# A change to a kernel

A Trainium2 kernel in Tile for eight cores. Each change is traced through the code before it is run; then its result is given, and at the end why.

## The inputs

From the reference program:

~~~python
kernel_name = 'mk_adj_preln_d1_adj_256_f98fdc'
def setup_float32(seed: int = 0):
    np.random.seed(seed)
    _w = jnp.asarray
    def _rec_inputs():
        import jax
        import jax.numpy as jnp
        _gk = jax.random.key(0)
        x = -0.0005207 + 1.001 * jax.random.normal(jax.random.fold_in(_gk, 1), (3327, 256), jnp.float32)
        _a = jax.random.bernoulli(jax.random.fold_in(_gk, 2), 0.00120228, (3327, 3327))
        _a = jnp.logical_or(_a, jnp.eye(3327, dtype=bool))
        _af = _a.astype(jnp.float32)
        _af = _af * jax.random.uniform(jax.random.fold_in(_gk, 3), (3327, 3327), jnp.float32, 0.05, 1)
        adj = _af
        return x, adj
    x, adj = _rec_inputs()
    def _L0_gnn_setup():
        import jax, jax.numpy as jnp
        import numpy as np
        D_IN = 256
        D_ATTN = 64
        STEPS = 2
        TOP_P = 0.9
        TAU = 1.0
        LN_EPS = 1e-05
        N_NODES = 8192
        def _top_p_attention(X, W1, W2, W3):
            q = X @ W1.T @ W2.T
            k = X @ W3.T
            logits = q @ k.T / TAU
            probs = jax.nn.softmax(logits, axis=-1)
            idx = jnp.argsort(-probs, axis=-1)
            sp = jnp.take_along_axis(probs, idx, axis=-1)
            cs = jnp.cumsum(sp, axis=-1)
            keep_sorted = cs - sp < TOP_P
            rows = jnp.arange(probs.shape[0])[:, None]
            mask = jnp.zeros(probs.shape, dtype=bool).at[rows, idx].set(keep_sorted)
            A = probs * mask
            return A / jnp.maximum(A.sum(-1, keepdims=True), 1e-12)
        key = jax.random.key(0)
        ks = jax.random.split(key, 8)
        N, d, da, steps = (N_NODES, D_IN, D_ATTN, STEPS)
        X = jax.random.normal(ks[0], (N, d), dtype=jnp.float32)
        S = jax.random.uniform(ks[1], (N, N), dtype=jnp.float32)
        W1 = jax.random.normal(ks[2], (da, d), dtype=jnp.float32) / np.sqrt(d)
        W2 = jax.random.normal(ks[3], (da, da), dtype=jnp.float32) / np.sqrt(da)
        W3 = jax.random.normal(ks[4], (da, d), dtype=jnp.float32) / np.sqrt(d)
        U1 = jax.random.normal(ks[5], (steps, d, d), dtype=jnp.float32) / np.sqrt(d)
        U2 = jax.random.normal(ks[6], (steps, d, d), dtype=jnp.float32) / np.sqrt(d)
        ln_g = jnp.ones((d,), dtype=jnp.float32)
        ln_b = jnp.zeros((d,), dtype=jnp.float32)
        return {'X': X, 'S': S, 'W1': W1, 'W2': W2, 'W3': W3, 'U1': U1, 'U2': U2, 'ln_g': ln_g, 'ln_b': ln_b}
    _L0_gnn_all = _L0_gnn_setup()
    _L0_gnn_in = {k: v for k, v in _L0_gnn_all.items() if k in ('W1', 'W2', 'W3', 'U1', 'U2', 'ln_g', 'ln_b', )}
    del _L0_gnn_all
    return {
        "x": x,
        "adj": adj,
        "L0_gnn_W1": _L0_gnn_in["W1"],
        "L0_gnn_W2": _L0_gnn_in["W2"],
        "L0_gnn_W3": _L0_gnn_in["W3"],
        "L0_gnn_U1": _L0_gnn_in["U1"],
        "L0_gnn_U2": _L0_gnn_in["U2"],
        "L0_gnn_ln_g": _L0_gnn_in["ln_g"],
        "L0_gnn_ln_b": _L0_gnn_in["ln_b"],
    }
def setup_inputs():
    return {k: jnp.asarray(v).astype(jnp.bfloat16) for k, v in setup_float32(0).items()}
~~~

## The kernel

This version passes the check below.

~~~python
import concourse.bass as bass
from concourse import mybir
from concourse.masks import make_identity
F32 = mybir.dt.float32
BF = mybir.dt.bfloat16
U16 = mybir.dt.uint16
I32 = mybir.dt.int32
U32 = mybir.dt.uint32
ALU = mybir.AluOpType
ACT = mybir.ActivationFunctionType
AX = mybir.AxisListType
N = 3327
NP = 3328
R = 416
D = 256
NT = 26
LN2 = 0.6931472
GROUPS = [list(range(8))]
def input_shard_spec():
    return {}
def kernel(tc, ins, outs):
    nc = tc.nc
    x, adj, out = ins["x"], ins["adj"], outs[0]
    W1, W2, W3 = ins["L0_gnn_W1"], ins["L0_gnn_W2"], ins["L0_gnn_W3"]
    U1, U2 = ins["L0_gnn_U1"], ins["L0_gnn_U2"]
    lng, lnb = ins["L0_gnn_ln_g"], ins["L0_gnn_ln_b"]
    V, S, G, PE = nc.vector, nc.scalar, nc.gpsimd, nc.tensor
    pid = nc.sync.partition_id()
    row0 = pid * R
    last = (pid * R + (R - 1)) % N
    with (
        tc.sbuf_pool(name="c", bufs=1) as cp,
        tc.sbuf_pool(name="mk", bufs=4) as mkp,
        tc.psum_pool(name="pw", bufs=3) as pw,
        tc.psum_pool(name="pm", bufs=2) as pm,
    ):
        def T(shape, dt, name):
            return cp.tile(shape, dt, name=name)
        def W():
            return pw.tile([128, 1024], F32, name="w")
        def TP():
            return M()[:].bitcast(BF)
        def M():
            return pm.tile([128, 512], F32, name="m")
        identf = T([128, 128], F32, "identf")
        make_identity(nc, identf[:])
        ident = T([128, 128], BF, "ident")
        V.tensor_copy(ident[:], identf[:])
        onesb = T([128, 128], BF, "onesb")
        V.memset(onesb[:], 1.0)
        onesf = T([128, 128], F32, "onesf")
        V.memset(onesf[:], 1.0)
        Gm = T([128, 128], F32, "Gm")
        V.tensor_tensor(Gm[:, 0:32], identf[:, 0:32], identf[:, 32:64], ALU.add)
        V.tensor_tensor(Gm[:, 0:32], Gm[:, 0:32], identf[:, 64:96], ALU.add)
        V.tensor_tensor(Gm[:, 0:32], Gm[:, 0:32], identf[:, 96:128], ALU.add)
        for g in range(1, 4):
            V.tensor_copy(Gm[:, 32 * g : 32 * g + 32], Gm[:, 0:32])
        xo = T([128, 4, D], BF, "xo")
        V.memset(xo[:, 3, :], 0.0)
        nc.sync.dma_start(
            out=xo[:, 0:3, :],
            in_=x[bass.ds(row0, 384), :].rearrange("(s p) d -> p s d", p=128),
        )
        nc.sync.dma_start(out=xo[0:31, 3, :], in_=x[bass.ds(row0 + 384, 31), :])
        nc.sync.dma_start(out=xo[31:32, 3, :], in_=x[bass.ds(last, 1), :])
        w1 = T([64, D], BF, "w1")
        w2 = T([64, 64], BF, "w2")
        w3 = T([64, D], BF, "w3")
        S.dma_start(out=w1[:], in_=W1[:, :])
        S.dma_start(out=w2[:], in_=W2[:, :])
        S.dma_start(out=w3[:], in_=W3[:, :])
        adjr = T([128, 4, NP], BF, "adjr")
        V.memset(adjr[:, :, N:NP], 0.0)
        for s in range(3):
            nc.sync.dma_start(out=adjr[:, s, 0:N], in_=adj[bass.ds(row0 + 128 * s, 128), :])
        nc.sync.dma_start(out=adjr[0:31, 3, 0:N], in_=adj[bass.ds(row0 + 384, 31), :])
        nc.sync.dma_start(out=adjr[31:32, 3, 0:N], in_=adj[bass.ds(last, 1), :])
        ur = T([128, 4, 2, D], BF, "ur")
        for n in range(2):
            S.dma_start(out=ur[:, n], in_=U1[n].rearrange("(h p) d -> p h d", p=128))
            S.dma_start(out=ur[:, 2 + n], in_=U2[n].rearrange("(h p) d -> p h d", p=128))
        gb = T([128, 2, D], BF, "gb")
        S.dma_start(out=gb[:, 0, :], in_=lng[None, :].broadcast_to((128, D)))
        S.dma_start(out=gb[:, 1, :], in_=lnb[None, :].broadcast_to((128, D)))
        negh = T([128, 4], F32, "negh")
        V.memset(negh[:], -0.5)
        def stats(src):
            st = T([128, 4, 6], F32, "lnst")
            mv = T([128, 4, 2], F32, "lnmv")
            rstd = T([128, 4], F32, "lnrstd")
            for s in range(4):
                V.bn_stats(st[:, s, :], src[:, s, :])
            for s in range(4):
                V.bn_aggr(mv[:, s, :], st[:, s, :])
            V.tensor_scalar(rstd[:], mv[:, :, 1], 1e-5, None, ALU.add)
            G.tensor_tensor(rstd[:], rstd[:], negh[:], ALU.pow)
            return mv, rstd
        Xo = T([128, 4, D], BF, "Xo")
        nb = T([128, 4], F32, "nb")
        mv, rstd = stats(xo)
        V.scalar_tensor_tensor(nb[:], mv[:, :, 0], -1.0, rstd[:], ALU.mult, ALU.mult)
        for s in range(2):
            S.activation(Xo[:, s, :], xo[:, s, :], ACT.Relu, bias=nb[:, s : s + 1], scale=rstd[:, s : s + 1])
        for s in range(2, 4):
            V.tensor_scalar(
                Xo[:, s, :], xo[:, s, :], rstd[:, s : s + 1], nb[:, s : s + 1], ALU.mult, ALU.add
            )
            V.tensor_scalar(Xo[:, s, :], Xo[:, s, :], 0.0, None, ALU.max)
        WqT = T([128, 2, 64], BF, "WqT")
        W3T = T([128, 2, 64], BF, "W3T")
        w2T = T([64, 64], BF, "w2T")
        m = M()
        mb = m[:].bitcast(BF)
        PE.transpose(mb[0:64, 0:64], w2[:], ident[0:64, 0:64])
        V.tensor_copy(w2T[:], mb[0:64, 0:64])
        m = M()
        mb = m[:].bitcast(BF)
        for h in range(2):
            PE.transpose(mb[:, 64 * h : 64 * h + 64], w3[:, 128 * h : 128 * h + 128], ident[0:64, 0:64])
        V.tensor_copy(W3T[:], mb[:, 0:128].rearrange("p (h a) -> p h a", h=2))
        m = M()
        for h in range(2):
            PE.matmul(m[:, 64 * h : 64 * h + 64], w1[:, 128 * h : 128 * h + 128], w2T[:], start=True, stop=True)
        V.tensor_copy(WqT[:], m[:, 0:128].rearrange("p (h a) -> p h a", h=2))
        UT = T([128, 4, 2, D], BF, "UT")
        for n in range(4):
            mb = TP()
            for h in range(2):
                for o in range(2):
                    PE.transpose(
                        mb[:, 256 * h + 128 * o : 256 * h + 128 * o + 128],
                        ur[:, n, o, 128 * h : 128 * h + 128], ident[:],
                    )
            S.copy(UT[:, n].rearrange("p h o -> p (h o)"), mb[:, 0:512])
        XT = T([128, 2, R], BF, "XT")
        for h in range(2):
            m = M()
            mb = m[:].bitcast(BF)
            for s in range(4):
                P = 128 if s < 3 else 32
                PE.transpose(mb[:, 128 * s : 128 * s + P], Xo[0:P, s, 128 * h : 128 * h + 128], ident[0:P, 0:P])
            V.tensor_copy(XT[:, h, :], mb[:, 0:R])
        qm = T([128, 384], BF, "qm")
        qa = T([128, 512], BF, "qa")
        q4 = T([128, 640], BF, "q4")
        ka = T([128, NP], BF, "ka")
        sel = T([128, 1], BF, "sel")
        lz = T([128, 4, 65], BF, "lz")
        for z in (qm[64:128, :], qa[64:128, :], q4[:], sel[:], lz[:]):
            V.memset(z, 0.0)
        G.memset(ka[64:128, :], 0.0)
        G.memset(ka[64:65, :], 1.0)
        V.memset(sel[64:65, :], 1.0)
        G.memset(ka[96:97, N:NP], -30000.0)
        for z in (qm[96:97, :], qa[96:97, :]):
            V.memset(z, 1.0)
        for g in range(4):
            V.memset(q4[96:97, 160 * g : 160 * g + 32], 1.0)
        k_own = T([64, R], BF, "k_own")
        def project(aT):
            m = M()
            for h in range(2):
                PE.matmul(m[0:64, 0:R], W3T[:, h, :], aT[:, h, :], start=h == 0, stop=h == 1)
            V.tensor_copy(k_own[:], m[0:64, 0:R])
            gather_k()
            m = M()
            for h in range(2):
                PE.matmul(m[0:64, 0:R], WqT[:, h, :], aT[:, h, :], start=h == 0, stop=h == 1)
            V.tensor_copy(qm[0:64, :], m[0:64, 0:384])
            S.copy(qa[0:64, 0:R], m[0:64, 0:R])
            S.copy(
                qa[0:64, 416:512].rearrange("k (g c) -> k g c", g=3),
                m[0:64, 384:R].unsqueeze(1).broadcast_to((64, 3, 32)),
            )
            V.tensor_copy(
                q4[0:64].rearrange("k (g c) -> k g c", c=160)[:, :, 0:32],
                m[0:64, 384:R].unsqueeze(1).broadcast_to((64, 4, 32)),
            )
        def gather_rows(src, dst):
            with tc.collective(replica_groups=GROUPS, shared_outs=[dst[:]], sems=1) as cc:
                (sem,) = cc.sems
                n = cc.remote_dma_broadcast_einops(
                    dst[:, 0:24, :].rearrange("p (r s) f -> p r (s f)", r=8),
                    src[:, 0:3, :].rearrange("p s f -> p (s f)"),
                    remote_sem=sem, repeat="R p f -> S p R f",
                )
                n += cc.remote_dma_broadcast_einops(
                    dst[:, 24:26, :], src[0:32, 3, :],
                    remote_sem=sem, repeat="R (a b) f -> S (R a) b f", sizes={"a": 16, "b": 2},
                )
                cc.wait_inc(sem, n, acquire=[dst[:]])
        def gather_k():
            with tc.collective(replica_groups=GROUPS, shared_outs=[ka[0:64, :]], sems=1) as cc:
                (sem,) = cc.sems
                n = cc.remote_dma_broadcast_einops(
                    ka[0:64, :].rearrange("p (r c) -> p r c", r=8), k_own[:],
                    remote_sem=sem, repeat="R p f -> S p R f",
                )
                cc.wait_inc(sem, n, acquire=[ka[0:64, :]])
        def jcols(ap, rem, t):
            if t < 24:
                o = R * (t // 3) + 128 * (t % 3)
                return ap[:, o : o + 128]
            return rem[:, 128 * (t - 24) : 128 * (t - 24) + 128]
        def remainder(ap):
            return ap.rearrange("p (r c) -> p r c", r=8)[:, :, 384:R].rearrange("p r (a b) -> p b r a", b=2)
        Xall = T([128, NT, D], BF, "Xall")
        project(XT)
        gather_rows(Xo, Xall)
        CW = [832, NP, NP, NP]
        es = [T([128, CW[c]], BF, f"e{c}") for c in range(4)]
        eT = T([128, NT, R], BF, "eT")
        junk = T([128, NP], BF, "junk")
        junkA = T([128, NP], BF, "junkA")
        tq = T([128, 4, 2], U16, "tq")
        V.memset(tq[:], 0x8000)
        tqf = tq[:].rearrange("p s two -> p (s two)").bitcast(F32)
        tqb = tq[:].bitcast(BF)
        Tb = T([128, R], BF, "Tb")
        kx = T([128, 256], BF, "kx")
        kj = T([128, NT, 65], BF, "kj")
        V.memset(kj[:, :, 64:65], 1.0)
        Gb = T([64, 65], BF, "Gb")
        qq = T([64, 512], BF, "qq")
        def state(name, w=1):
            return T([128, 4, w] if w > 1 else [128, 4], F32, name)
        mx, negm, sx, ss = state("mx", 4), state("negm"), state("sx", 4), state("ss")
        tgt, tgti, mom = state("tgt"), state("tgti"), state("mom", 2)
        var, sd, ysl, mv2, g0, g1, g2 = [state(n) for n in ("var", "sd", "ysl", "mv2", "g0", "g1", "g2")]
        st = T([128, 2, 4, 2], F32, "st")
        cur = state("cur", 2)
        cm, nm = state("cm"), state("nm")
        wd, dy, fr = state("wd"), state("dy"), state("fr")
        fD, gA, sA, xA = state("fD"), T([128, 2], F32, "gA"), T([128, 2], F32, "sA"), T([128, 2], F32, "xA")
        tl, rk = state("tl"), state("rk")
        h16 = T([128, 4], F32, "h16")
        V.memset(h16[:], 0.5)
        nh4 = T([128, 4], F32, "nh4")
        V.memset(nh4[:], -0.5)
        def chunks(c):
            if c == 0:
                return [(0, 832)]
            return [(0, 1024), (1024, 1024), (2048, 1024), (3072, 256)]
        def logits(c, off, n):
            w = M() if n == 256 else W()
            if c:
                for b in range(0, n, 512):
                    nb = min(512, n - b)
                    PE.matmul(
                        w[:, b : b + nb], qm[:, 128 * c - 128 : 128 * c],
                        ka[:, off + b : off + b + nb], start=True, stop=True,
                    )
                return w[:, 0:n]
            for b in range(2):
                for g in range(4):
                    PE.matmul(
                        w[:, 512 * b : 512 * b + 416], q4[:, 128 * g : 128 * g + 128],
                        ka[:, 832 * g + 416 * b : 832 * g + 416 * b + 416],
                        start=g == 0, stop=g == 3,
                    )
            return w[:].rearrange("p (b c) -> p b c", b=2)[:, :, 0:416]
        def attention(K, early, late):
            V.memset(mx[:], -3.0e38)
            V.memset(sx[:], 0.0)
            V.memset(tl[:], 0.0)
            def chunkmax(c, i):
                v = logits(c, *chunks(c)[i])
                V.tensor_reduce(mx[:, c, i : i + 1], v, AX.X if c else AX.XY, ALU.max)
            def setmax(c):
                if c:
                    V.tensor_reduce(g0[:, c : c + 1], mx[:, c, :], AX.X, ALU.max)
                else:
                    V.tensor_copy(g0[:, 0:1], mx[:, 0, 0:1])
                V.tensor_scalar(lz[:, c, 64:65], g0[:, c : c + 1], -1.0, None, ALU.mult)
                if c:
                    V.tensor_copy(negm[:, c : c + 1], lz[:, c, 64:65])
                m = M()
                PE.matmul(m[0:65, 0:128], lz[:, c, :], ident[:], start=True, stop=True)
                if c:
                    V.tensor_copy(qa[64:65, 128 * c - 128 : 128 * c], m[64:65, 0:128])
                else:
                    V.tensor_reduce(
                        qa[64:65, 384:416], m[64:65, 0:128].rearrange("o (g r) -> o r g", g=4), AX.X, ALU.min
                    )
                    V.tensor_copy(
                        qa[64:65, 416:512].rearrange("k (g c) -> k g c", g=3),
                        qa[64:65, 384:416].unsqueeze(1).broadcast_to((1, 3, 32)),
                    )
                    m = M()
                    PE.matmul(m[:, 0:1], qa[:, 384:512], sel[:], start=True, stop=True)
                    V.tensor_copy(negm[:, 0:1], m[:, 0:1])
            def chunkexp(c, i):
                off, n = chunks(c)[i]
                v = logits(c, off, n)
                eo = es[c][:, off : off + n]
                if c == 0:
                    eo = eo.rearrange("p (b c) -> p b c", b=2)
                S.activation(eo, v, ACT.Exp, bias=negm[:, c : c + 1], accum_out=sx[:, c, i : i + 1])
            def gram():
                for u in range(2):
                    wb = TP()
                    for t in range(13):
                        o = 128 * (13 * u + t)
                        PE.transpose(wb[:, 64 * t : 64 * t + 64], ka[0:64, o : o + 128], ident[0:64, 0:64])
                    S.copy(kj[:, 13 * u : 13 * u + 13, 0:64], wb[:, 0:832].rearrange("p (t a) -> p t a", a=64))
                m = M()
                for t in range(NT):
                    PE.matmul(m[0:64, 0:65], kj[:, t, 0:64], kj[:, t, :], start=t == 0, stop=t == NT - 1)
                S.activation(Gb[:], m[0:64, 0:65], ACT.Copy, scale=1.0 / NP)
                m = M()
                PE.matmul(m[0:64, :], Gb[:, 0:64], qa[0:64, :], start=True, stop=True)
                V.tensor_tensor(qq[:], m[0:64, :], qa[0:64, :], ALU.mult)
                m = M()
                for c in range(4):
                    o = 128 * c - 128 if c else 384
                    PE.matmul(m[:, 2 * c : 2 * c + 1], qa[0:64, o : o + 128], Gb[:, 64:65], start=True, stop=True)
                    PE.matmul(m[:, 2 * c + 1 : 2 * c + 2], qq[:, o : o + 128], onesb[0:64, 0:1], start=True, stop=True)
                V.tensor_copy(mom[:].rearrange("p c k -> p (c k)"), m[:, 0:8])
                V.tensor_tensor(var[:], mom[:, :, 0], mom[:, :, 0], ALU.mult)
                V.tensor_tensor(var[:], mom[:, :, 1], var[:], ALU.subtract)
                V.tensor_scalar(var[:], var[:], 0.0025, None, ALU.max)
                G.tensor_tensor(sd[:], var[:], h16[:], ALU.pow)
                G.tensor_tensor(ysl[:], var[:], nh4[:], ALU.pow)
                G.tensor_scalar(sd[:], sd[:], 128 / LN2, None, ALU.mult)
            def group_sum(dst, part):
                m = M()
                mm = PE.matmul(m[:, 0:1], Gm[:], part, start=True, stop=True)
                V.tensor_copy(dst, m[:, 0:1])
                return mm
            def guess_ready(a, b):
                s = slice(a, b)
                V.tensor_tensor(g1[:, s], mom[:, s, 0], negm[:, s], ALU.add)
                V.scalar_tensor_tensor(g0[:, s], var[:, s], 0.5, g1[:, s], ALU.mult, ALU.add)
                V.tensor_scalar(g0[:, s], g0[:, s], 127 * LN2 + 8.10982, None, ALU.add)
                V.tensor_tensor(mv2[:, s], g1[:, s], var[:, s], ALU.add)
                V.tensor_scalar(mv2[:, s], mv2[:, s], 128 / LN2, 127.0 * 128, ALU.mult, ALU.add)
            def guess(a, b):
                s = slice(a, b)
                c = max(a, 1)
                V.tensor_reduce(ss[:, c:b], sx[:, c:b, :], AX.X, ALU.add)
                V.tensor_scalar(tgt[:, s], ss[:, s], 0.1, None, ALU.mult)
                V.scalar_tensor_tensor(
                    g2[:, s], tgt[:, s].bitcast(I32), LN2 / 2**23, g0[:, s], ALU.mult, ALU.subtract
                )
                V.tensor_scalar(
                    st[:, 0, s, 0], tgt[:, s].bitcast(I32), 1.0 / 65536, -1512.0, ALU.mult, ALU.add
                )
                V.tensor_scalar(g2[:, s], g2[:, s], -6.4, -0.05, ALU.max, ALU.min)
                V.tensor_scalar(g1[:, s], g2[:, s], 0.0787, 1.0304, ALU.mult, ALU.add)
                V.tensor_tensor(g1[:, s], g1[:, s], g2[:, s], ALU.mult)
                V.scalar_tensor_tensor(g1[:, s], g1[:, s], 0.6763, sd[:, s], ALU.add, ALU.mult)
                V.tensor_tensor(g1[:, s], g1[:, s], mv2[:, s], ALU.add)
                V.scalar_tensor_tensor(tq[:, s, 1], g1[:, s], 16255.0, st[:, 0, s, 0], ALU.min, ALU.max)
            def bracket(a, b):
                s = slice(a, b)
                V.tensor_copy(cur[:, s, 0], tq[:, s, 1])
                V.tensor_copy(tgti[:, s], tgt[:, s].bitcast(I32))
                V.memset(st[:, 1, s, 0], 16256.0)
                for k in range(2):
                    V.tensor_tensor(g2[:, s], st[:, k, s, 0], cur[:, s, 0], ALU.subtract)
                    V.scalar_tensor_tensor(
                        st[:, k, s, 1], g2[:, s], 0.5 * 1.8 / 128 * 2**23, ysl[:, s], ALU.mult, ALU.mult
                    )
            def eval_v(c):
                return V.scalar_tensor_tensor(
                    junk[:, 0 : CW[c]], es[c][:], tqf[:, c : c + 1], es[c][:], ALU.is_le, ALU.mult,
                    accum_out=fD[:, c : c + 1],
                )
            def eval_s(c):
                jk = junkA[:, 0 : CW[c]]
                S.activation(jk, es[c][:], ACT.Relu, bias=tqf[:, c : c + 1], scale=-1.0, accum_out=gA[:, c : c + 1])
                S.activation(jk, es[c][:], ACT.Sign, bias=tqf[:, c : c + 1], scale=-1.0, accum_out=sA[:, c : c + 1])
                V.scalar_tensor_tensor(
                    gA[:, c : c + 1], tqf[:, c : c + 1], -0.5 * CW[c], gA[:, c : c + 1], ALU.mult, ALU.add
                )
            for i in range(4):
                chunkmax(1, i)
            setmax(1)
            chunkmax(0, 0)
            setmax(0)
            for c in (2, 3):
                for i in range(4):
                    chunkmax(c, i)
                    chunkexp(c - 1, i)
                setmax(c)
                if c == 2:
                    chunkexp(0, 0)
                    group_sum(ss[:, 0:1], sx[:, 0, 0:1])
                    gram()
                    guess_ready(0, 3)
            guess_ready(3, 4)
            for i in range(4):
                chunkexp(3, i)
            guess(0, 3)
            eval_v(0)
            group_sum(fD[:, 0:1], fD[:, 0:1])
            eval_v(1)
            bracket(0, 3)
            guess(3, 4)
            eval_v(2)
            eval_v(3)
            bracket(3, 4)
            for b in range(2):
                G.tensor_copy(
                    kx[:, 128 * b : 128 * b + 128].rearrange("p (r a) -> p r a", r=8), remainder(ka[:])[:, b]
                )
            for u in range(NT // 2):
                w = W()
                for v in range(2):
                    PE.matmul(
                        w[:, 512 * v : 512 * v + R], jcols(ka[:], kx[:], 2 * u + v), qa[:, 0:R], start=True, stop=True
                    )
                S.activation(
                    eT[:, 2 * u : 2 * u + 2, :], w[:].rearrange("p (b c) -> p b c", b=2)[:, :, 0:R], ACT.Exp
                )
            for it in range(K):
                if it:
                    V.scalar_tensor_tensor(xA[:, 1:2], sA[:, 1:2], 0.5, tqf[:, 1:2], ALU.mult, ALU.mult)
                    V.tensor_tensor(fD[:, 1:2], xA[:, 1:2], gA[:, 1:2], ALU.subtract)
                V.tensor_tensor(cm[:], fD[:], tgt[:], ALU.is_gt)
                V.tensor_tensor(nm[:], fD[:], tgt[:], ALU.is_le)
                interp = it < 3
                if interp:
                    V.tensor_tensor(cur[:, :, 1], fD[:].bitcast(I32), tgti[:], ALU.subtract)
                w = 2 if interp else 1
                def up(k, mask):
                    if interp:
                        V.copy_predicated(
                            st[:, k], mask[:].bitcast(U32).unsqueeze(2).broadcast_to((128, 4, 2)), cur[:]
                        )
                    else:
                        V.copy_predicated(st[:, k, :, 0], mask[:].bitcast(U32), cur[:, :, 0])
                up(1, cm)
                up(0, nm)
                V.copy_predicated(tl[:], nm[:].bitcast(U32), fD[:])
                if it == K - 1:
                    break
                lo, hi = st[:, 0], st[:, 1]
                if interp:
                    V.scalar_tensor_tensor(dy[:], hi[:, :, 1], 1.0, lo[:, :, 1], ALU.add, ALU.subtract)
                    V.tensor_tensor(wd[:], hi[:, :, 0], lo[:, :, 0], ALU.subtract)
                    V.reciprocal(dy[:], dy[:])
                    V.scalar_tensor_tensor(fr[:], lo[:, :, 1], -1.0, dy[:], ALU.mult, ALU.mult)
                    V.tensor_scalar(fr[:], fr[:], 0.03, 0.97, ALU.max, ALU.min)
                    V.tensor_tensor(fr[:], fr[:], wd[:], ALU.mult)
                    V.tensor_tensor(tq[:, :, 1], fr[:], lo[:, :, 0], ALU.add)
                else:
                    V.tensor_tensor(wd[:], hi[:, :, 0], lo[:, :, 0], ALU.add)
                    V.tensor_scalar(tq[:, :, 1], wd[:], 0.5, None, ALU.mult)
                ev = eval_v(2)
                if it in early:
                    with tc.issue_after(ev.ins):
                        early[it]()
                eval_s(0)
                V.scalar_tensor_tensor(xA[:, 0:1], sA[:, 0:1], 0.5, tqf[:, 0:1], ALU.mult, ALU.mult)
                V.tensor_tensor(fD[:, 0:1], xA[:, 0:1], gA[:, 0:1], ALU.subtract)
                eval_v(3)
                eval_s(1)
                gs = group_sum(fD[:, 0:1], fD[:, 0:1])
                V.tensor_copy(cur[:, :, 0], tq[:, :, 1])
                if interp:
                    V.tensor_scalar(st[:, :, :, 1], st[:, :, :, 1], 0.5, None, ALU.mult)
                if it in late:
                    with tc.issue_after(gs.ins):
                        late[it]()
            V.tensor_copy(tq[:, :, 1], st[:, 0, :, 0])
            V.scalar_tensor_tensor(rk[:], tgt[:], 10.0, tl[:], ALU.mult, ALU.subtract)
            V.reciprocal(rk[:], rk[:])
            dg = T([128, 4, 128], BF, "dg")
            m = M()
            for c in range(4):
                P, o = (128, 128 * c - 128) if c else (32, 384)
                V.tensor_scalar(dg[:, c, 0:P], ident[:, 0:P], tqb[:, c, 1:2], None, ALU.mult)
                PE.matmul(m[:, o : o + P], onesb[:], dg[:, c, 0:P], start=True, stop=True)
            V.tensor_copy(Tb[:], m[:, 0:R])
            for u in range(NT // 2):
                mk = mkp.tile([128, 2, R], BF, name="mk")
                ev = eT[:, 2 * u : 2 * u + 2, :]
                V.tensor_tensor(mk[:], ev, Tb[:].unsqueeze(1).broadcast_to((128, 2, R)), ALU.is_gt)
                (G if u in (1, 3, 5, 7, 9) else V).tensor_tensor(ev, ev, mk[:], ALU.mult)
        XfT = T([128, 2, R], BF, "XfT")
        zacc = T([128, 4, D], F32, "zacc")
        V.memset(zacc[:, 3, :], 0.0)
        xb = T([128, 4, D], F32, "xb")
        XfT = T([128, 2, R], BF, "XfT")
        XaT = T([128, 2, R], BF, "XaT")
        aT = T([128, NT, R], BF, "aT")
        adjx = T([128, 4, 256], BF, "adjx")
        rr = T([128, 4], F32, "rr")
        V.memset(rr[:], 0.0)
        Vo = T([128, 4, D], BF, "Vo")
        V2o = T([128, 4, D], BF, "V2o")
        V2all = adjr[:, 0:2, :].rearrange("p a c -> p (a c)").rearrange("p (t d) -> p t d", d=D)
        Vall = adjr[:, 2:4, :].rearrange("p a c -> p (a c)").rearrange("p (t d) -> p t d", d=D)
        for s in range(4):
            P = 128 if s < 3 else 32
            for b in range(2):
                G.tensor_copy(
                    adjx[0:P, s, 128 * b : 128 * b + 128].rearrange("p (r a) -> p r a", r=8),
                    remainder(adjr[0:P, s, :])[:, b],
                )
        def rowtile(s):
            return 128 if s < 3 else 32
        def times_u(w, s, a, un, first, last):
            P = rowtile(s)
            for h in range(2):
                PE.matmul(
                    w[0:P, 256 * s : 256 * s + 256], a[:, h, 128 * s : 128 * s + P], UT[:, un, h, :],
                    start=first and h == 0, stop=last and h == 1,
                )
        held = {}
        def transposes(lo, hi):
            held["t"] = []
            for t0 in range(lo, hi, 4):
                wb = W()[:].bitcast(BF)
                n = min(4, hi - t0)
                held["t"].append((t0, n, wb))
                for v in range(n):
                    for s in range(4):
                        P = rowtile(s)
                        o = 1024 * (v // 2) + R * (v % 2) + 128 * s
                        PE.transpose(
                            wb[:, o : o + P], jcols(adjr[0:P, s, :], adjx[0:P, s, :], t0 + v), ident[0:P, 0:P]
                        )
        def evacuate():
            for t0, n, wb in held["t"]:
                for v in range(0, n, 2):
                    V.tensor_copy(
                        aT[:, t0 + v : t0 + v + 2, :].rearrange("p t i -> p (t i)"),
                        wb[:, 512 * v : 512 * v + 2 * R],
                    )
        def times_x(lo, hi):
            if lo == 0:
                wa, wb = W(), W()
                held["x"] = [wa[:, 0:R], wa[:, 512 : 512 + R], wb[:, 0:R]]
            acc = held["x"]
            for t in range(lo, hi):
                for h in range(2):
                    PE.matmul(acc[h], Xall[:, t, 128 * h : 128 * h + 128], aT[:, t, :], start=t == 0, stop=t == NT - 1)
                PE.matmul(acc[2], onesb[:], aT[:, t, :], start=t == 0, stop=t == NT - 1)
        def finish_x():
            acc = held["x"]
            for h in range(2):
                V.tensor_tensor(XfT[:, h, :], acc[h], XT[:, h, :], ALU.add)
            for s in range(4):
                P = rowtile(s)
                V.scalar_tensor_tensor(
                    junk[0:P, 0:P], acc[2][0:P, 128 * s : 128 * s + P], 1.0, identf[0:P, 0:P],
                    ALU.mult, ALU.mult, accum_out=rr[0:P, s : s + 1],
                )
            V.tensor_scalar(rr[:], rr[:], 1.0, None, ALU.add)
            V.reciprocal(rr[:], rr[:])
        def v1():
            held["v"] = w = W()
            for s in range(4):
                times_u(w, s, XfT, 1, True, True)
        def v2():
            held["v"] = w = W()
            for s in range(4):
                times_u(w, s, XaT, 3, True, True)
        def send_v2():
            w = held["v"]
            S.copy(V2o[:, 0:3, :].rearrange("p s d -> p (s d)"), w[:, 0:768])
            S.copy(V2o[0:32, 3, :], w[0:32, 768:1024])
            gather_rows(V2o, V2all)
        def h_terms(tiles):
            if 0 in tiles:
                held["h"], held["r"] = W(), W()
            for s in tiles:
                P = rowtile(s)
                w = held["h"]
                times_u(w, s, XaT, 2, True, False)
                PE.matmul(w[0:P, 256 * s : 256 * s + 256], ident[0:P, 0:P], Xo[0:P, s, :], start=False, stop=True)
                w = held["r"]
                times_u(w, s, XfT, 0, True, False)
                for t in range(NT):
                    PE.matmul(
                        w[0:P, 256 * s : 256 * s + 256], aT[:, t, 128 * s : 128 * s + P], Vall[:, t, :],
                        start=False, stop=False,
                    )
                PE.matmul(w[0:P, 256 * s : 256 * s + 256], ident[0:P, 0:P], Vo[0:P, s, :], start=False, stop=True)
        def h_sum():
            for s in range(4):
                P = rowtile(s)
                d = slice(256 * s, 256 * s + 256)
                V.tensor_copy(zacc[0:P, s, :], held["h"][0:P, d])
                V.scalar_tensor_tensor(
                    zacc[0:P, s, :], held["r"][0:P, d], rr[0:P, s : s + 1], zacc[0:P, s, :], ALU.mult, ALU.add
                )
            G.tensor_tensor(xb[:], xo[:], gb[:, 1, :].unsqueeze(1).broadcast_to((128, 4, D)), ALU.add)
        attention(
            7,
            {1: evacuate, 2: evacuate, 3: evacuate, 5: finish_x},
            {0: lambda: transposes(0, 12), 1: lambda: transposes(12, 24), 2: lambda: transposes(24, 26),
             3: lambda: times_x(0, 13), 4: lambda: times_x(13, NT), 5: v1},
        )
        for s in range(4):
            P = rowtile(s)
            S.activation(
                Vo[0:P, s, :], held["v"][0:P, 256 * s : 256 * s + 256], ACT.Copy, scale=rr[0:P, s : s + 1]
            )
        gather_rows(Vo, Vall)
        def weighted(vall):
            w = W()
            acc = [w[:, 0:R], w[:, 512 : 512 + R]]
            for t in range(NT):
                for h in range(2):
                    PE.matmul(acc[h], vall[:, t, 128 * h : 128 * h + 128], eT[:, t, :], start=t == 0, stop=t == NT - 1)
            return acc
        rkb = T([128, R], F32, "rkb")
        dgf = T([128, 4, 128], F32, "dgf")
        m = M()
        for c in range(4):
            P, o = (128, 128 * c - 128) if c else (32, 384)
            G.tensor_scalar(dgf[:, c, 0:P], identf[:, 0:P], rk[:, c : c + 1], None, ALU.mult)
            PE.matmul(m[:, o : o + P], onesf[:], dgf[:, c, 0:P], start=True, stop=True)
        S.copy(rkb[:], m[:, 0:R])
        accs = weighted(Xall)
        for h in range(2):
            V.tensor_tensor(XaT[:, h, :], accs[h], rkb[:], ALU.mult)
        project(XaT)
        attention(
            7, {1: send_v2, 5: h_sum}, {0: v2, 2: lambda: h_terms((0, 1)), 3: lambda: h_terms((2, 3))}
        )
        accs = weighted(V2all)
        avT = [T([128, R], BF, f"avT{h}") for h in range(2)]
        V.tensor_copy(avT[0][:], accs[0])
        S.copy(avT[1][:], accs[1])
        res = T([128, 4, D], BF, "res")
        O3 = T([32, 8 * D], BF, "O3")
        Oall = Xall[:].rearrange("p t d -> p (t d)")
        def finish(tiles, name):
            n = len(tiles)
            bs, mv, rstd = T([128, n, 6], F32, "bs" + name), T([128, n, 2], F32, "mv" + name), T([128, n], F32, "rs" + name)
            for i, s in enumerate(tiles):
                P = rowtile(s)
                mb = TP()
                for h in range(2):
                    PE.transpose(mb[0:P, 128 * h : 128 * h + 128], avT[h][:, 128 * s : 128 * s + P], ident[:])
                V.scalar_tensor_tensor(
                    zacc[0:P, s, :], mb[0:P, 0:256], rk[0:P, (s + 1) % 4 : (s + 1) % 4 + 1], zacc[0:P, s, :],
                    ALU.mult, ALU.add,
                )
                V.bn_stats(bs[:, i, :], zacc[:, s, :])
            for i in range(n):
                V.bn_aggr(mv[:, i, :], bs[:, i, :])
            V.tensor_scalar(rstd[:], mv[:, :, 1], 1e-5, None, ALU.add)
            G.tensor_tensor(rstd[:], rstd[:], negh[:, 0:n], ALU.pow)
            for i, s in enumerate(tiles):
                V.scalar_tensor_tensor(
                    zacc[:, s, :], zacc[:, s, :], mv[:, i, 0:1], gb[:, 0, :], ALU.subtract, ALU.mult
                )
            for i, s in enumerate(tiles):
                V.scalar_tensor_tensor(
                    res[:, s, :], zacc[:, s, :], rstd[:, i : i + 1], xb[:, s, :], ALU.mult, ALU.add
                )
        def share(src_, dst):
            n = cc.remote_dma_broadcast_einops(
                dst.rearrange("p (r f) -> p r f", r=8), src_, remote_sem=sem, repeat="R p f -> S p R f"
            )
            return n
        def store(eng, row, P, r, src_):
            eng.dma_start(
                out=bass.AP(out[0:1, :].tensor, D * row, [[D, P], [R * D, r], [1, D]]),
                in_=src_,
            )
        finish((0, 1), "a")
        oa = Oall[:, 0 : 8 * 512]
        with tc.collective(replica_groups=GROUPS, shared_outs=[oa], sems=1) as cc:
            (sem,) = cc.sems
            n = share(res[:, 0:2, :].rearrange("p s d -> p (s d)"), oa)
            cc.wait_inc(sem, n, acquire=[oa])
        finish((2, 3), "b")
        ob, oc = Oall[:, 4096 : 4096 + 2048], O3[:]
        with tc.collective(replica_groups=GROUPS, shared_outs=[ob, oc], sems=1) as cc:
            (sem,) = cc.sems
            n = share(res[:, 2, :], ob)
            n += share(res[0:32, 3, :], oc)
            cc.wait_inc(sem, n, acquire=[ob, oc])
        oav = oa.rearrange("p (r s d) -> p s r d", r=8, s=2)
        store(nc.sync, 0, 128, 8, oav[:, 0])
        store(S, 128, 128, 8, oav[:, 1])
        obv, ocv = ob.rearrange("p (r d) -> p r d", r=8), oc.rearrange("p (r d) -> p r d", r=8)
        store(nc.sync, 256, 128, 8, obv)
        store(S, 384, 31, 8, ocv[0:31])
        store(S, 415, 1, 7, ocv[31:32, 0:7])
~~~

## The check

Each version is built for the chip and then run in the instruction-level simulator with its race detector on. The run must end, and the outputs must be finite and agree with the reference within bounds. A version can fail by a data race, a semaphore race, a deadlock, NaN or inf, wrong values, a read of memory that it has not written, or a refusal by the build. The simulator fills memory that was never written with NaN and refuses most reads of bytes that still belong to an earlier tile. Tile gives a tile its slot at its first write; tiles of one tag take their slots in the order in which the code first writes them, while other ready work may be reordered; a deadlock over slots is found when the kernel is built.

## Change 1, to the kernel above

~~~diff
--- before.py
+++ after.py
@@ -15,6 +15,8 @@
 D = 256
 NT = 26
 LN2 = 0.6931472
+MASKS = [(0, 1), (1, 0), (2, 1), (3, 0), (4, 1), (5, 0), (6, 1), (7, 0), (8, 1), (9, 0), (10, 0), (11, 0), (12, 0)]
+USES = [1, 0, 3, 2, 5, 4, 7, 6, 9, 10, 8, 11, 12]
 GROUPS = [list(range(8))]
 def input_shard_spec():
     return {}
@@ -164,6 +166,7 @@
                 PE.matmul(m[0:64, 0:R], W3T[:, h, :], aT[:, h, :], start=h == 0, stop=h == 1)
             V.tensor_copy(k_own[:], m[0:64, 0:R])
             gather_k()
+            gram_own(aT)
             m = M()
             for h in range(2):
                 PE.matmul(m[0:64, 0:R], WqT[:, h, :], aT[:, h, :], start=h == 0, stop=h == 1)
@@ -177,6 +180,34 @@
                 q4[0:64].rearrange("k (g c) -> k g c", c=160)[:, :, 0:32],
                 m[0:64, 384:R].unsqueeze(1).broadcast_to((64, 4, 32)),
             )
+        def share(cc, sem, src, dst):
+            return cc.remote_dma_broadcast_einops(
+                dst.rearrange("p (r f) -> p r f", r=8), src, remote_sem=sem, repeat="R p f -> S p R f"
+            )
+        kr = T([128, 4, 65], BF, "kr")
+        V.memset(kr[:], 0.0)
+        V.memset(kr[:, 0:3, 64:65], 1.0)
+        V.memset(kr[0:32, 3, 64:65], 1.0)
+        gown = T([64, 65], BF, "gown")
+        gall = T([64, 8 * 65], BF, "gall")
+        def gram_own(aT):
+            m = M()
+            for s in range(4):
+                P = 128 if s < 3 else 32
+                for h in range(2):
+                    PE.matmul(
+                        m[0:P, 64 * s : 64 * s + 64], aT[:, h, 128 * s : 128 * s + P], W3T[:, h, :],
+                        start=h == 0, stop=h == 1,
+                    )
+            S.copy(kr[:, 0:3, 0:64], m[:, 0:192].rearrange("p (s a) -> p s a", s=3))
+            S.copy(kr[0:32, 3, 0:64], m[0:32, 192:256])
+            m = M()
+            for s in range(4):
+                PE.matmul(m[0:64, 0:65], kr[:, s, 0:64], kr[:, s, :], start=s == 0, stop=s == 3)
+            S.copy(gown[:], m[0:64, 0:65])
+            with tc.collective(replica_groups=GROUPS, shared_outs=[gall[:]], sems=1) as cc:
+                (sem,) = cc.sems
+                cc.wait_inc(sem, share(cc, sem, gown[:], gall[:]), acquire=[gall[:]])
         def gather_rows(src, dst):
             with tc.collective(replica_groups=GROUPS, shared_outs=[dst[:]], sems=1) as cc:
                 (sem,) = cc.sems
@@ -219,8 +250,6 @@
         tqb = tq[:].bitcast(BF)
         Tb = T([128, R], BF, "Tb")
         kx = T([128, 256], BF, "kx")
-        kj = T([128, NT, 65], BF, "kj")
-        V.memset(kj[:, :, 64:65], 1.0)
         Gb = T([64, 65], BF, "Gb")
         qq = T([64, 512], BF, "qq")
         def state(name, w=1):
@@ -232,7 +261,8 @@
         cur = state("cur", 2)
         cm, nm = state("cm"), state("nm")
         wd, dy, fr = state("wd"), state("dy"), state("fr")
-        fD, gA, sA, xA = state("fD"), T([128, 2], F32, "gA"), T([128, 2], F32, "sA"), T([128, 2], F32, "xA")
+        fD, f0 = state("fD"), T([128, 1], F32, "f0")
+        gA, sA, xA = [[T([128, 1], F32, n + str(c)) for c in range(2)] for n in "gsx"]
         tl, rk = state("tl"), state("rk")
         h16 = T([128, 4], F32, "h16")
         V.memset(h16[:], 0.5)
@@ -298,15 +328,11 @@
                     eo = eo.rearrange("p (b c) -> p b c", b=2)
                 S.activation(eo, v, ACT.Exp, bias=negm[:, c : c + 1], accum_out=sx[:, c, i : i + 1])
             def gram():
-                for u in range(2):
-                    wb = TP()
-                    for t in range(13):
-                        o = 128 * (13 * u + t)
-                        PE.transpose(wb[:, 64 * t : 64 * t + 64], ka[0:64, o : o + 128], ident[0:64, 0:64])
-                    S.copy(kj[:, 13 * u : 13 * u + 13, 0:64], wb[:, 0:832].rearrange("p (t a) -> p t a", a=64))
                 m = M()
-                for t in range(NT):
-                    PE.matmul(m[0:64, 0:65], kj[:, t, 0:64], kj[:, t, :], start=t == 0, stop=t == NT - 1)
+                for r in range(8):
+                    PE.matmul(
+                        m[0:64, 0:65], ident[0:64, 0:64], gall[:, 65 * r : 65 * r + 65], start=r == 0, stop=r == 7
+                    )
                 S.activation(Gb[:], m[0:64, 0:65], ACT.Copy, scale=1.0 / NP)
                 m = M()
                 PE.matmul(m[0:64, :], Gb[:, 0:64], qa[0:64, :], start=True, stop=True)
@@ -369,16 +395,17 @@
                 )
             def eval_s(c):
                 jk = junkA[:, 0 : CW[c]]
-                S.activation(jk, es[c][:], ACT.Relu, bias=tqf[:, c : c + 1], scale=-1.0, accum_out=gA[:, c : c + 1])
-                S.activation(jk, es[c][:], ACT.Sign, bias=tqf[:, c : c + 1], scale=-1.0, accum_out=sA[:, c : c + 1])
+                S.activation(jk, es[c][:], ACT.Relu, bias=tqf[:, c : c + 1], scale=-1.0, accum_out=gA[c][:])
+                S.activation(jk, es[c][:], ACT.Sign, bias=tqf[:, c : c + 1], scale=-1.0, accum_out=sA[c][:])
                 V.scalar_tensor_tensor(
-                    gA[:, c : c + 1], tqf[:, c : c + 1], -0.5 * CW[c], gA[:, c : c + 1], ALU.mult, ALU.add
+                    gA[c][:], tqf[:, c : c + 1], -0.5 * CW[c], gA[c][:], ALU.mult, ALU.add
                 )
             for i in range(4):
                 chunkmax(1, i)
             setmax(1)
             chunkmax(0, 0)
             setmax(0)
+            gram()
             for c in (2, 3):
                 for i in range(4):
                     chunkmax(c, i)
@@ -387,7 +414,6 @@
                 if c == 2:
                     chunkexp(0, 0)
                     group_sum(ss[:, 0:1], sx[:, 0, 0:1])
-                    gram()
                     guess_ready(0, 3)
             guess_ready(3, 4)
             for i in range(4):
@@ -416,8 +442,8 @@
                 )
             for it in range(K):
                 if it:
-                    V.scalar_tensor_tensor(xA[:, 1:2], sA[:, 1:2], 0.5, tqf[:, 1:2], ALU.mult, ALU.mult)
-                    V.tensor_tensor(fD[:, 1:2], xA[:, 1:2], gA[:, 1:2], ALU.subtract)
+                    V.scalar_tensor_tensor(xA[1][:], sA[1][:], 0.5, tqf[:, 1:2], ALU.mult, ALU.mult)
+                    V.tensor_tensor(fD[:, 1:2], xA[1][:], gA[1][:], ALU.subtract)
                 V.tensor_tensor(cm[:], fD[:], tgt[:], ALU.is_gt)
                 V.tensor_tensor(nm[:], fD[:], tgt[:], ALU.is_le)
                 interp = it < 3
@@ -453,11 +479,11 @@
                     with tc.issue_after(ev.ins):
                         early[it]()
                 eval_s(0)
-                V.scalar_tensor_tensor(xA[:, 0:1], sA[:, 0:1], 0.5, tqf[:, 0:1], ALU.mult, ALU.mult)
-                V.tensor_tensor(fD[:, 0:1], xA[:, 0:1], gA[:, 0:1], ALU.subtract)
+                V.scalar_tensor_tensor(xA[0][:], sA[0][:], 0.5, tqf[:, 0:1], ALU.mult, ALU.mult)
+                V.tensor_tensor(f0[:], xA[0][:], gA[0][:], ALU.subtract)
                 eval_v(3)
                 eval_s(1)
-                gs = group_sum(fD[:, 0:1], fD[:, 0:1])
+                gs = group_sum(fD[:, 0:1], f0[:])
                 V.tensor_copy(cur[:, :, 0], tq[:, :, 1])
                 if interp:
                     V.tensor_scalar(st[:, :, :, 1], st[:, :, :, 1], 0.5, None, ALU.mult)
@@ -465,8 +491,6 @@
                     with tc.issue_after(gs.ins):
                         late[it]()
             V.tensor_copy(tq[:, :, 1], st[:, 0, :, 0])
-            V.scalar_tensor_tensor(rk[:], tgt[:], 10.0, tl[:], ALU.mult, ALU.subtract)
-            V.reciprocal(rk[:], rk[:])
             dg = T([128, 4, 128], BF, "dg")
             m = M()
             for c in range(4):
@@ -474,12 +498,13 @@
                 V.tensor_scalar(dg[:, c, 0:P], ident[:, 0:P], tqb[:, c, 1:2], None, ALU.mult)
                 PE.matmul(m[:, o : o + P], onesb[:], dg[:, c, 0:P], start=True, stop=True)
             V.tensor_copy(Tb[:], m[:, 0:R])
-            for u in range(NT // 2):
+            V.scalar_tensor_tensor(rk[:], tgt[:], 10.0, tl[:], ALU.mult, ALU.subtract)
+            V.reciprocal(rk[:], rk[:])
+            for u, on_pool in MASKS:
                 mk = mkp.tile([128, 2, R], BF, name="mk")
                 ev = eT[:, 2 * u : 2 * u + 2, :]
                 V.tensor_tensor(mk[:], ev, Tb[:].unsqueeze(1).broadcast_to((128, 2, R)), ALU.is_gt)
-                (G if u in (1, 3, 5, 7, 9) else V).tensor_tensor(ev, ev, mk[:], ALU.mult)
-        XfT = T([128, 2, R], BF, "XfT")
+                (G if on_pool else V).tensor_tensor(ev, ev, mk[:], ALU.mult)
         zacc = T([128, 4, D], F32, "zacc")
         V.memset(zacc[:, 3, :], 0.0)
         xb = T([128, 4, D], F32, "xb")
@@ -604,9 +629,13 @@
         def weighted(vall):
             w = W()
             acc = [w[:, 0:R], w[:, 512 : 512 + R]]
-            for t in range(NT):
+            order = [2 * u + v for u in USES for v in range(2)]
+            for t in order:
                 for h in range(2):
-                    PE.matmul(acc[h], vall[:, t, 128 * h : 128 * h + 128], eT[:, t, :], start=t == 0, stop=t == NT - 1)
+                    PE.matmul(
+                        acc[h], vall[:, t, 128 * h : 128 * h + 128], eT[:, t, :],
+                        start=t == order[0], stop=t == order[-1],
+                    )
             return acc
         rkb = T([128, R], F32, "rkb")
         dgf = T([128, 4, 128], F32, "dgf")
@@ -627,7 +656,7 @@
         avT = [T([128, R], BF, f"avT{h}") for h in range(2)]
         V.tensor_copy(avT[0][:], accs[0])
         S.copy(avT[1][:], accs[1])
-        res = T([128, 4, D], BF, "res")
+        ra, rb_ = T([128, 2, D], BF, "ra"), T([128, 2, D], BF, "rb_")
         O3 = T([32, 8 * D], BF, "O3")
         Oall = Xall[:].rearrange("p t d -> p (t d)")
         def finish(tiles, name):
@@ -653,34 +682,27 @@
                 )
             for i, s in enumerate(tiles):
                 V.scalar_tensor_tensor(
-                    res[:, s, :], zacc[:, s, :], rstd[:, i : i + 1], xb[:, s, :], ALU.mult, ALU.add
-                )
-        def share(src_, dst):
-            n = cc.remote_dma_broadcast_einops(
-                dst.rearrange("p (r f) -> p r f", r=8), src_, remote_sem=sem, repeat="R p f -> S p R f"
-            )
-            return n
+                    (ra if s < 2 else rb_)[:, s % 2, :], zacc[:, s, :], rstd[:, i : i + 1], xb[:, s, :], ALU.mult, ALU.add
+                )
         def store(eng, row, P, r, src_):
             eng.dma_start(
                 out=bass.AP(out[0:1, :].tensor, D * row, [[D, P], [R * D, r], [1, D]]),
                 in_=src_,
             )
+        def exchange(*pairs):
+            with tc.collective(replica_groups=GROUPS, shared_outs=[d for _, d in pairs], sems=1) as cc:
+                (sem,) = cc.sems
+                n = sum(share(cc, sem, a, d) for a, d in pairs)
+                cc.wait_inc(sem, n, acquire=[d for _, d in pairs])
         finish((0, 1), "a")
         oa = Oall[:, 0 : 8 * 512]
-        with tc.collective(replica_groups=GROUPS, shared_outs=[oa], sems=1) as cc:
-            (sem,) = cc.sems
-            n = share(res[:, 0:2, :].rearrange("p s d -> p (s d)"), oa)
-            cc.wait_inc(sem, n, acquire=[oa])
-        finish((2, 3), "b")
-        ob, oc = Oall[:, 4096 : 4096 + 2048], O3[:]
-        with tc.collective(replica_groups=GROUPS, shared_outs=[ob, oc], sems=1) as cc:
-            (sem,) = cc.sems
-            n = share(res[:, 2, :], ob)
-            n += share(res[0:32, 3, :], oc)
-            cc.wait_inc(sem, n, acquire=[ob, oc])
+        exchange((ra[:].rearrange("p s d -> p (s d)"), oa))
         oav = oa.rearrange("p (r s d) -> p s r d", r=8, s=2)
         store(nc.sync, 0, 128, 8, oav[:, 0])
         store(S, 128, 128, 8, oav[:, 1])
+        finish((2, 3), "b")
+        ob, oc = aT[:].rearrange("p t i -> p (t i)")[:, 0:2048], O3[:]
+        exchange((rb_[:, 0, :], ob), (rb_[0:32, 1, :], oc))
         obv, ocv = ob.rearrange("p (r d) -> p r d", r=8), oc.rearrange("p (r d) -> p r d", r=8)
         store(nc.sync, 256, 128, 8, obv)
         store(S, 384, 31, 8, ocv[0:31])
~~~

### Trace

**Step 1. The diff, hunk by hunk.**
- Constants `MASKS` and `USES`: 13 pairs and 13 indices, which drive the mask loop and reorder `weighted`.
- `project`: calls `gram_own(aT)` after `gather_k()`.
- New `share`, `kr` [128,4,65], `gown` [64,65], `gall` [64,520] and `gram_own`: two pm tiles of tag "m" and one collective.
- `kj` removed.
- `gA`, `sA`, `xA`: from [128,2] tiles to lists of [128,1] tiles in pool `c`, named `n + str(c)` for n in "gsx". `f0` is new.
- `gram`: 8 identity matmuls over `gall` replace 26 transposes and 26 matmuls.
- `eval_s` and the search loop use the new tiles. `gram()` moves before the c loop.
- `rk` moves after `Tb`. The mask engine is taken from `MASKS`. One duplicate `XfT` is dropped.
- `weighted`: order taken from `USES`.
- Tail: `res` is split into `ra` and `rb_`, `exchange` is added, the first stores move earlier, and `ob` moves into `aT`.

**Step 2. Orders.** The first members of `MASKS` are 0,1,2,...,12, each once. `USES` is 1,0,3,2,5,4,7,6,9,10,8,11,12, so all of 0..12 appear once. `order` then has 26 entries, first 2 and last 25. `start=t == order[0]` fires at t=2 and `stop` at t=25. The two accumulators sit at columns 0 and 512 of a [128,1024] fp32 tile, which are separate 2 KiB banks, so neither start clears the other's bits. The sums are complete.

**Step 3. Own Gram matrix.** Are all bytes of `kr` written? `V.memset(kr[:], 0.0)` covers the whole tile. Ones go to rows 0:128 of s 0..2 and rows 0:32 of s 3, which is 384+32=416 rows. The copies read `m[:, 0:192]` and `m[0:32, 192:256]`. Both are written by the matmuls: s=0 fills columns 0:64, s=2 fills 128:192, and s=3 fills 192:256 on P=32.

Each s finishes h=0,1 before the next start. By the Trainium skill's PSUM page, a start clears bits and not data, so earlier finished columns survive. Rows 32:128 of s=3 stay zero and add nothing.

The second matmul group contracts 128 rows per s into [64,65]. Summing eight cores counts 3328 rows, which is what the removed code summed over `ka`. The bf16 `gown` adds a rounding that only affects a starting guess and a slope. This closes.

**Step 4. The exchange of gall.** `share` views [64,520] as p r f with f=65, and the source is [64,65], so the shapes agree. Both `shared_outs` and `acquire` name `gall[:]`. `gram` reads 65r : 65r+65, with 455:520 last, all inside. The stationary operand is `ident[0:64, 0:64]` and both operands are bf16 on partitions 0:64. All bytes are acquired before the read. How the collective holds back a peer's second write to `gall` is not printed here.

**Step 5. The earlier gram().** It reads `qa[0:64, :]`. Columns 0:416 and 416:512 are both written in `project`. `setmax` writes row 64 only. Its outputs `mom`, `var`, `sd` and `ysl` are consumed by `guess_ready` and later. Its three pm tiles are used one after another, each evacuated before the tile two later needs its slot. No wait in this chain leads back on itself.

**Step 6. The new names in pool `c`.** What names does `[[T([128, 1], F32, n + str(c)) for c in range(2)] for n in "gsx"]` yield?
- n="g": "g0", "g1"
- n="s": "s0", "s1"
- n="x": "x0", "x1"

Does any tile already carry one of these? An earlier printed line has `[state(n) for n in ("var", "sd", "ysl", "mv2", "g0", "g1", "g2")]`, and `state` calls `T([128, 4], F32, name)`. So "g0" and "g1" are each used twice in the same pool, whose `bufs=1`.

Does an equal name mean a shared slot? `W()` makes every tile as `pw.tile(..., name="w")` and rotates over `bufs=3`. `M()` does the same with "m" and `mk` with "mk". So the name given is the tag, and tiles of one tag share the pool's slots. With one slot, the second tile of tag "g0" cannot be written until the first is released, and the release depends on all accessors of the first.

**Step 7. Following the two tiles of tag "g0".** Call the state tile A and the tile `gA[0]` B.
- First write of A: `setmax(1)` in the first attention, `V.tensor_reduce(g0[:, c : c + 1], mx[:, c, :], ...)`. A takes the slot.
- First write of B: trip it=0 of the search, `eval_s(0)`, `accum_out=gA[c][:]`. B needs A's slot.
- Last accesses of A: in the second `attention(...)`, again `setmax`, `guess_ready` and `guess`, because `g0` is made once, outside `attention`.

So B's Relu in the first attention waits for A's release, which waits for the second attention. The second attention's `setmax` reads logits from `qm` and `ka`, made by `project(XaT)`. `XaT` comes from `weighted(Xall)` over `eT`, masked by `Tb`. `Tb` comes from `tq`, from `st[:, 0]`, which is updated under masks from `fD`. `fD[:, 0:1]` is `group_sum(fD[:, 0:1], f0[:])`, and `f0` is computed from `gA[0]`, which is B. The cycle is closed.

Tag "g1" gives the same shape: the state `g1` is written in `guess_ready` in both attentions, and `gA[1]` is first written by `eval_s(1)` at it=0.

**Step 8. Could other reuse of a name excuse this?** `dg` is created in each call of `attention` under one name, but the first `dg` is finished before the second is written. The old second `XfT` doubled a name whose first tile was never written, so that one took no slot. Neither interleaves its uses as A and B do. "s0", "s1", "x0", "x1", "f0", "ra" and "rb_" collide with no printed name; the `es` tiles are "e0".."e3".

**Step 9. The tail.** `ra` and `rb_` are [128,2,D], and `s % 2` maps 2,3 to 0,1. `rb_[0:32, 1, :]` is a [32,256] source for `O3`. `ob` is 2048 columns of `aT`, which holds 26·416=10816, and `aT`'s last readers are the `h_terms` matmuls of the second attention, which feed `zacc` and so come before `finish`. The stores cover rows 0:128, 128:256, 256:384, 384:415 and 415, as before. No separate fault appears.

**Step 10. Weighing.** The only fault found is the doubled tag "g0"/"g1" in a one-slot pool with interleaved lifetimes. It holds on every schedule, because the data chain runs from `gA[0]` through the threshold to the second attention's `g0`. Slots are assigned while the kernel is built, so the forecast is that the build finds a deadlock over slots before any instruction is simulated.

Verdict before the run: it deadlocks (chance of passing: 4 in 100).

### Result

The version deadlocked.

~~~text
concourse.bass_interp.DeadlockException: Deadlock detected!
Tile g0_335 (needed by I-657, InstActivation from kernel.py::398) is waiting for a slot of tag 'g0' (without tag= or offset=, a tile's tag is its name) of pool 'c' (bufs=1); all of that tag's slots are held by g0_323.
If the tiles on a line above must be live at the same time, raise bufs= for their tag or give some of them another tag.
Core 0, ins I-658, InstActivation from kernel.py::399 deadlocked waiting for instruction I-657, InstActivation from kernel.py::398 to complete in instruction I-658
Core 0, ins I-659, InstTensorScalarPtr from kernel.py::400 deadlocked waiting for instruction I-657, InstActivation from kernel.py::398 to complete in instruction I-659
Core 0, ins I-660, InstTensorScalarPtr from kernel.py::482 deadlocked waiting for instruction I-658, InstActivation from kernel.py::399 to complete in instruction I-660
Core 0, ins I-661, InstTensorTensor from kernel.py::483 deadlocked waiting for instruction I-660, InstTensorScalarPtr from kernel.py::482 to complete in instruction I-661
Core 0, ins I-661, InstTensorTensor from kernel.py::483 deadlocked waiting for instruction I-659, InstTensorScalarPtr from kernel.py::400 to complete in instruction I-661
Core 0, ins I-663, InstActivation from kernel.py::398 deadlocked waiting for instruction I-658, InstActivation from kernel.py::399 to complete in instruction I-663
Core 0, ins I-664, InstActivation from kernel.py::399 deadlocked waiting for instruction I-663, InstActivation from kernel.py::398 to complete in instruction I-664
Core 0, ins I-665, InstTensorScalarPtr from kernel.py::400 deadlocked waiting for instruction I-663, InstActivation from kernel.py::398 to complete in instruction I-665
Core 0, ins I-667, InstMatmult from kernel.py::354 deadlocked waiting for instruction I-661, InstTensorTensor from kernel.py::483 to complete in instruction I-667
Core 0, ins I-668, InstTensorCopy from kernels/kernel.
~~~

## Trying a fix

Steps 6 and 7 found this fault: g0_335 is the new `gA[0]`, first written by the Relu of `eval_s` in I-657, and g0_323, holding the single slot of tag 'g0' in pool 'c', is the state tile `g0`. Tag "g1" repeats the slip. Distinct names for the three lists cure both.

~~~diff
--- before.py
+++ after.py
@@ -263,5 +263,5 @@
         wd, dy, fr = state("wd"), state("dy"), state("fr")
         fD, f0 = state("fD"), T([128, 1], F32, "f0")
-        gA, sA, xA = [[T([128, 1], F32, n + str(c)) for c in range(2)] for n in "gsx"]
+        gA, sA, xA = [[T([128, 1], F32, n + "A" + str(c)) for c in range(2)] for n in "gsx"]
         tl, rk = state("tl"), state("rk")
         h16 = T([128, 4], F32, "h16")
~~~

The lists now carry the tags gA0, gA1, sA0, sA1, xA0 and xA1, none of which another printed tile uses, so `g0` and `g1` keep their slots alone. The two extra one-column tiles take little room, and the removed `kj` and `res` free far more than the change adds. The remaining risk is a fault that the deadlock hid, chiefly in the new `gall` exchange or the output exchange into `aT`. Chance of passing: 82 in 100.

The patched version passed the check.

The run confirms that separate tags let the build order the kernel and that the rest of the change passes as a whole; the patched version was not run on a chip. The patch cures the fault and gives up nothing. Renaming the `sA` and `xA` lists was not needed. "the removed `kj` and `res` free far more" is wrong about `res`: `ra` and `rb_` take the same bytes again. No other printed name needs mending.

## Why change 1 failed

Without tag= or offset=, a tile's tag is its name, as the message states, and with bufs=1 a second tile of that tag needs the first one's release. That release depends on all accessors of the first, here including those in the second attention, whose inputs are computed from the second tile's values. Before the change the search used three single tiles, "gA", "sA" and "xA", whose names collided with nothing.

On a chip. The build stops while the instructions are being ordered, so no program exists and nothing reaches a chip.

The trace in hindsight. The forecast before the run was right. Steps 6 and 7 decided it and hold: they spelled out the generated names and followed the data to a use in the second attention. Step 6 inferred from `W()` and `M()` that a name serves as a tag; the message confirms it. Step 4 left open how a peer's second write to `gall` is held back; the patched version passed with this exchange unchanged. The order changes, the own Gram matrix, the earlier `gram()` and the tail, cleared in steps 2, 3, 5 and 9, also stand in it, though no run tested any of them alone.

To carry over. When a change generates tile names by string arithmetic, write out every name and compare it with the names already used in that pool: with bufs=1 and neither tag= nor offset=, two tiles of one name deadlock over the slot when some use of the earlier tile depends, directly or through other instructions, on a write of the later one.
